# A change to a kernel

A Trainium2 kernel in raw Bass. Each change is traced through the code before it is run; then its result is given, and at the end why.

## The inputs

From the reference program:

~~~python
kernel_name = 'mk_decoder_preln_d1_seqx_r4_104d21'
~~~

The reference program's inputs, by name, type and shape:

~~~text
x: float32 [8, 512, 256]
ctx_1024: float32 [8, 512, 256]
mask_BxSxS2_ik1: int32 [8, 512, 512]
L0_attn_ln_g: float32 [256]
L0_attn_ln_b: float32 [256]
L0_attn_w_qkvb: float32 [256, 1024]
L0_attn_b_qkvb: float32 [1024]
L0_attn_w_out: float32 [256, 256]
L0_attn_b_out: float32 [256]
L0_xattn_gamma: float32 [256]
L0_xattn_beta: float32 [256]
L0_ffn_ln_g: float32 [256]
L0_ffn_ln_b: float32 [256]
L0_ffn_w1: float32 [1024, 256]
L0_ffn_w2: float32 [256, 1024]
~~~

## The kernel

This version passes the check below. Parts that the changes do not touch are left out, as marked.

~~~python
import math
from contextlib import ExitStack
import numpy as np
import concourse.bass as bass
from concourse import mybir
F32 = mybir.dt.float32
BF16 = mybir.dt.bfloat16
I32 = mybir.dt.int32
ALU = mybir.AluOpType
ACT = mybir.ActivationFunctionType
AX = mybir.AxisListType
P = 128
B, S, D = 8, 512, 256
NH, HD = 16, 16
NW = S // P
NT = B * NW
DC = D // P
FF = 1024
FC = FF // P
CT = 16
NCK = S // CT
CW = NH * CT
CONSTS = 16
SEED = float(0x5F3759DF)
SEG = 128
LN_EPS = 1e-5
NORM_EPS = 1e-6
NEG = -9000000000000000.0
ROUND = 12582912.0
BITS = 31
BLOCK = (18, 17)
SAMPLES, SAMPLE, SAMPLE_EVERY = (5, 8), 96, (96, 256)
EDGES = 4
# ... lines 34 to 40 stand in the diff
GROUPS = [(0, 2), (2, 4), (4, 6), (6, 7), (7, 8)]
ON_POOL = 28
GROUP_OF = [[b0 <= b < b1 for b0, b1 in GROUPS].index(True) for b, _ in ORDER]
LAST_OF = [max(n for n in range(NT) if GROUP_OF[n] == q) for q in range(len(GROUPS))]
def by_step(first):
    at = {}
    for q in range(len(GROUPS)):
        for k, n in enumerate(n for n in range(NT) if GROUP_OF[n] == q):
            at.setdefault(first[q] + k // 2, []).append(n)
# ... lines 50 to 62 left out
class Chain:
    def __init__(self, engine, sem):
        self.engine, self.sem, self.k = engine, sem, 0
    def issue(self, instruction):
        self.k += 1
        instruction.then_inc(self.sem, 1)
        return self.k
    def need(self, place):
        self.engine.wait_ge(self.sem, place)
    def __call__(self, instruction):
        self.need(self.issue(instruction))
    def restart(self):
        self.engine.sem_clear(self.sem)
        self.k = 0
def decoder(nc, x, ctx, mask, ln_g, ln_b, w_qkvb, b_qkvb, w_out, b_out, x_gamma, x_beta,
# ... lines 78 to 83 left out
    with ExitStack() as stack:
        def sb(name, shape, dt=F32):
            return stack.enter_context(nc.sbuf_tensor(name, shape, dt))
        def sem(name):
            return stack.enter_context(nc.semaphore(name))
        xs = sb("xs", [P, NT, D])
        ident = sb("ident", [P, P])
        ident_b = sb("ident_b", [P, P], BF16)
        ones = sb("ones", [P, P])
        stats = sb("stats", [P, NT, 6])
        mean = sb("mean", [P, NT])
        factors = sb("factors", [P, 2, NT])
        rstd, scale1 = factors[:, 0, :], factors[:, 1, :]
        shift1 = sb("shift1", [P, NT])
        tmp = [sb(f"tmp{k}", [P, NT]) for k in range(4)]
        scrap = [sb(f"scrap{k}", [P, D], BF16)[:, :] for k in range(2)]
        sums_of = sb("sums_of", [P, 4, NT])
        qr, qs, s1, s2 = (sums_of[:, k, :] for k in range(4))
        variances, newton = sums_of[:, 0:2, :], sums_of[:, 2:4, :]
        w1q = sb("w1q", [P, FC, D], BF16)
        w2q = sb("w2q", [P, DC, FF], BF16)
        w2t = w1q
        gam = sb("gam", [P, 2])
# ... lines 107 to 119 stand in the diff
        def take(n):
            at[0] += n
            assert at[0] <= ARENA
            return arena[:, at[0] - n:at[0]]
        y = arena[:, ARENA - NT * D:ARENA].rearrange("p (n d) -> p n d", n=NT)
        xc = y
        ctx_s = [take(NW * D).rearrange("p (k n) -> p k n", k=NW) for _ in range(2)]
        mask_s = [take(NW * S).bitcast(I32).rearrange("p (w n) -> p w n", w=NW) for _ in range(2)]
# ... lines 128 to 130 left out
        cbuf = take(NH * 48)
# ... lines 132 to 135 left out
        PR = take(1920)
# ... lines 137 to 141 left out
        sexp_flat, kexp_flat, wq_flat = take(NH * P), take(NH // 2 * P), take(DC * 4 * D)
        sexp = sexp_flat.rearrange("p (h n) -> p h n", h=NH)
        kexp = kexp_flat.rearrange("p (b n) -> p b n", b=NH // 2)
# ... lines 145 to 147 left out
        nT += [take(D).rearrange("p (c t) -> p c t", c=DC) for _ in range(2)]
        assert at[0] <= ARENA - NT * D, at[0]
        for c0, m0 in ((third, third + NW * D), (betas_at, betas_at + 4 * CW + NH * P)):
# ... lines 151 to 156 stand in the diff
        probT = [attn[0][:, (2 + k) * S:(3 + k) * S] for k in range(2)]
        posm = [kexp_flat[:, k * S:(k + 1) * S] for k in range(2)]
        xg_s, xb_s, fg_s, fb_s = (sexp_flat[:, k * D:(k + 1) * D] for k in range(4))
# ... lines 160 to 163 left out
        work = sb("work", [P, WORK])
# ... lines 165 to 178 left out
        rn_wide = take_work(CW)
        nrm = [take_work(NH) for _ in range(3)]
# ... lines 181 to 235 left out
        ps = [stack.enter_context(nc.psum_tensor(f"ps{k}", [P, 512], F32)) for k in range(4)]
        psG = stack.enter_context(nc.psum_tensor("psG", [P, 1024], F32))
        psX = stack.enter_context(nc.psum_tensor("psX", [P, 512], F32))
        psY = stack.enter_context(nc.psum_tensor("psY", [P, 512], F32))
        psT = [psG[:, 0:512], psG[:, 512:1024]]
        psO = [psX[:, 0:D], psY[:, 0:D]]
# ... lines 242 to 251 stand in the diff
            sem(n) for n in ("u_done ut_ready pre1 pre2 prod1 prod2 sexp_dve kt_ready rn_ready k_ready c_ready "
                             "x_done").split()]
        (sexp_act, upd_out, ust_ready, kexp_ready, att_out, kraw_ready, oT_ready, dq_ready, beta_ready, nT_ready, qe_ready,
         xn_ready, xr_ready) = [sem(n) for n in (
             "sexp_act upd_out ust_ready kexp_ready att_out kraw_ready oT_ready dq_ready beta_ready nT_ready qe_ready "
             "xn_ready xr_ready").split()]
        (s_mm, uT_mm, g1_mm, g2_mm, ret_mm, rn_T, att_mm, k_mm, q_mm, beta_mm, n_mm, o_mm, w_mm, xn_T) = [
            sem(n) for n in ("s_mm uT_mm g1_mm g2_mm ret_mm rn_T att_mm k_mm q_mm beta_mm n_mm o_mm w_mm "
                             "xn_T").split()]
        att_masked, xb_ready, seeded, half_masked, pool_chain = (sem(n) for n in "att_masked xb_ready seeded half_masked pool_chain".split())
        ctx_in = [sem(f"ctx_in{k}") for k in range(4)]
        (ctx_T, ctxT_ready, q_ready, q_T, qT_ready, logit_mm, logit_ready, prob_ready,
         prob_T, probT_ready, pv_ready, y_ready) = [sem(n) for n in (
             "ctx_T ctxT_ready q_ready q_T qT_ready logit_mm logit_ready prob_ready "
             "prob_T probT_ready pv_ready y_ready").split()]
        (hq_ready, hq_T, hqT_ready, up_mm, act_own, gabs,
         gr_ready, gc_ready, ga_ready, gd_ready, down_mm, out_ready, stored) = [sem(n) for n in (
             "hq_ready hq_T hqT_ready up_mm act_own gabs "
             "gr_ready gc_ready ga_ready gd_ready down_mm out_ready stored").split()]
        yn_ready, hr_ready, tok_mm, picked, cand_ready = [sem(n) for n in "yn_ready hr_ready tok_mm picked cand_ready".split()]
        (means_known, squares_known, q_known, yn_known, hn_known, hn_ready, xbeta_ready, y_scaled, x2_ready, h_scaled,
         h_ready, h_last, habs_ready, cand_taken) = [sem(n) for n in (
             "means_known squares_known q_known yn_known hn_known hn_ready xbeta_ready y_scaled x2_ready h_scaled "
             "h_ready h_last habs_ready cand_taken").split()]
        found = sem("found")
        part = [sem(f"part{k}") for k in range(2)]
        whole = [sem(f"whole{k}") for k in range(2)]
        slow_part = [sem(f"slow_part{k}") for k in range(2)]
        slow_whole = [sem(f"slow_whole{k}") for k in range(2)]
        slow_own = [sem(f"slow_own{k}") for k in range(2)]
        scale_ready = [sem(f"scale_ready{k}") for k in range(2)]
# ... lines 283 to 290 left out
        def context_bank(b, c):
            return ((ps[3][:, :], psG[:, 512:1024]), (ps[2][:, :], psX[:, :]))[b][c]
# ... lines 293 to 295 left out
        def turned_norms_bank(m):
            return psS if m < 2 else ps[1]
        def wraw_piece(p):
            return flat(wraw[p // 4])[:, p % 4 * 512:p % 4 * 512 + 512]
        def load_x(engine, k, b):
            first, last = X_GROUPS[k]
            rows = x[b:b + 1, first * CT:last * CT, :].rearrange("a (n t) d -> t (a n) d", t=CT)
# ... lines 303 to 309 stand in the diff
            for b in range(B):
                load_x(sp, 1, b)
            sp.dma_start(wo_s, w_out.rearrange("(c p) n -> p c n", p=P)).then_inc(wo_in, 16)
            sp.dma_start(bb_s, everywhere(b_out)).then_inc(wo_in, 16)
            for b in range(B):
                load_x(sp, 2, b)
            sp.dma_start(wraw[0], w1.rearrange("(c p) n -> p c n", p=P)).then_inc(wraw_in, 16)
            sp.dma_start(wraw[1], w2.rearrange("(c p) n -> p c n", p=P)).then_inc(wraw_in, 16)
# ... lines 318 to 320 left out
            for j in range(NCK):
# ... lines 322 to 326 left out
                if j == NCK - 2:
                    sp.wait_ge(ret_mm, NCK)
                    for t, vec in ((xg_s, x_gamma), (xb_s, x_beta), (fg_s, f_g), (fb_s, f_b)):
                        sp.dma_start(t[:, :], everywhere(vec)).then_inc(const_in, 16)
                if j == NCK - 1:
                    sp.wait_ge(u_done, NCK)
                    context(2)
                sp.wait_ge(x_done, j + 1)
                for b in range(B):
                    sp.dma_start(xs[c * CT:(c + 1) * CT, w * B + b, :], xc[b * CT:(b + 1) * CT, j, :]).then_inc(xs_in[w], 16)
            sp.wait_ge(o_mm, NCK)
# ... lines 338 to 348 left out
        def _(pool):
# ... lines 350 to 358 left out
            G.affine_select(out=blocks, in_=blocks, compare_op=ALU.is_ge, fill=0.0, base=HD - 1,
                            pattern=[[HD, NH // DC], [0, HD]], channel_multiplier=-1).then_inc(consts, 1)
            G.affine_select(out=ident[:, :], in_=ident[:, :], compare_op=ALU.not_equal, fill=1.0,
                            base=0, pattern=[[-1, P]], channel_multiplier=1).then_inc(consts, 1)
            pool.wait_ge(consts, 3)
            G.tensor_copy(ident_b[:, :], ident[:, :]).then_inc(consts, 1)
            G.memset(cbuf, 0.0).then_inc(consts, 1)
            for k in range(5):
                G.memset(padded[:, 2 * k, :], 0.0).then_inc(consts, 1)
            G.memset(kexp.rearrange("p b n -> p (b n)"), 0.0).then_inc(consts, 1)
            G.memset(sexp.rearrange("p h n -> p (h n)"), 0.0).then_inc(consts, 1)
            G.memset(ust.rearrange("p e n -> p (e n)"), 0.0).then_inc(consts, 1)
            G.memset(G3, 0.0).then_inc(consts, 1)
            pool.wait_ge(consts, 14)
            g3 = G3.rearrange("p (q t s) -> p q t s", t=2, s=4)
            for t in range(2):
                G.memset(g3[:, :, t, 2 + t], 1.0).then_inc(consts, 1)
            def mask_attention(j):
                pool.wait_ge(att_out, 4 * (j + 1))
                keys = attn[j % 2].rearrange("p (h t) -> p h t", h=NH)
                G.affine_select(out=keys, in_=keys, compare_op=ALU.is_ge, fill=0.0, base=0,
                                pattern=[[0, NH], [1, P]], channel_multiplier=-1).then_inc(half_masked, 1)
                pool.wait_ge(half_masked, j + 1)
                pairs = attn[j % 2].rearrange("p (h b t) -> p h b t", h=NH, t=CT)
                G.affine_select(out=pairs, in_=pairs, compare_op=ALU.is_ge, fill=0.0, base=0,
                                pattern=[[0, NH], [-CT, B], [0, CT]], channel_multiplier=1).then_inc(att_masked, 1)
            own = Chain(pool, pool_chain)
            def key_norms(m):
                pool.wait_ge(seeded, m + 1)
                ss, root, sqr = nrm
                for n in range(3):
                    own(G.tensor_tensor(sqr, root, root, ALU.mult))
                    own(G.tensor_tensor(sqr, sqr, ss, ALU.mult))
                    own(G.tensor_scalar(sqr, sqr, -0.5, 1.5, ALU.mult, ALU.add))
                    if n < 2:
                        own(G.tensor_tensor(root, root, sqr, ALU.mult))
                pool.wait_ge(rn_T, m)
                wide = [t.rearrange("p (h a) -> p h a", a=1).broadcast_to([P, NH, HD]) for t in (sqr, root)]
                G.tensor_tensor(rn_wide.rearrange("p (h d) -> p h d", d=HD), wide[0], wide[1], ALU.mult).then_inc(rn_ready, 1)
            def bounded_weights(p):
# ... lines 399 to 405 stand in the diff
                pool.wait_ge(u_done, j + 1)
                pool.wait_ge(xr_ready, j + 1)
                G.tensor_tensor(xc[:, j, :], xc[:, j, :], bb_s, ALU.add).then_inc(xb_ready, 1)
                mask_attention(j)
                if j + 3 < NCK:
                    key_norms(j + 3)
# ... lines 412 to 434 left out
            pool.wait_ge(const_in, 64)
# ... lines 436 to 447 left out
        def _(act):
# ... lines 449 to 479 left out
            def attention_out(j, r):
# ... lines 481 to 483 left out
                A.activation(attn[j % 2][:, r * 512:(r + 1) * 512], ps[(2, 0)[r % 2]][:, :], ACT.Copy).then_inc(att_out, 1)
            def keys(m):
                act.wait_ge(k_mm, m + 1)
                act.wait_ge(n_mm, m)
                for f in range(DC):
                    A.activation(kq[m % 4][:, f * P:(f + 1) * P], ps[1][:, f * P:(f + 1) * P], ACT.Identity,
                                 bias=bcol[:, DC + f:DC + f + 1])
                    last = A.activation(sq[:, f * P:(f + 1) * P], ps[1][:, f * P:(f + 1) * P], ACT.Square,
                                        bias=bcol[:, DC + f:DC + f + 1])
                last.then_inc(kraw_ready, 1)
            def outputs_turned(j):
                act.wait_ge(o_mm, j + 1)
                act.wait_ge(w_mm, j)
                A.activation(oT.rearrange("p (h t) -> p h t", t=CT),
                             psR[j % 2][:, :].rearrange("p (h k t) -> p h k t", k=2, t=CT)[:, :, 1], ACT.Copy, scale=-1.0).then_inc(oT_ready, 1)
            def queries(m):
                act.wait_ge(q_mm, m + 1)
                for f in range(DC):
                    last = A.activation(kq[m % 4][:, CW + f * P:CW + (f + 1) * P], ps[2][:, f * P:(f + 1) * P], ACT.Identity,
                                        bias=bcol[:, f:f + 1])
                last.then_inc(dq_ready, 1)
            def betas(m):
                act.wait_ge(beta_mm, m + 1)
                for f in range(DC):
                    last = A.activation(beta[m % 4][:, f * P:(f + 1) * P], ps[0][:, f * P:(f + 1) * P], ACT.Sigmoid,
                                        bias=bcol[:, 3 * DC + f:3 * DC + f + 1])
                last.then_inc(beta_ready, 1)
            def scaled_by_feature(m):
                act.wait_ge(xn_T, m + 1)
                for c in range(DC):
                    last = A.activation(nT[m % 4][:, c, :], ps[0][:, c * P:(c + 1) * P], ACT.Identity,
                                        bias=lnb_s[:, c:c + 1], scale=lng_s[:, c:c + 1])
                last.then_inc(nT_ready, 1)
            def queries_by_parity(j):
                act.wait_ge(att_mm, 4 * j)
                act.wait_ge(dq_ready, j + 1)
                for e in range(2):
                    last = A.activation(qe[:, :, e, :], kq[j % 4][:, CW:2 * CW].rearrange("p (f t) -> p f t", f=DC),
# ... lines 522 to 528 stand in the diff
                             bias=mean[:, i:i + 1], scale=scale1[:, i:i + 1]).then_inc(xn_ready, 1)
            def residual(j):
# ... lines 531 to 551 stand in the diff
                else:
                    act.wait_ge(abs_ready, p)
                A.activation(w1q[:, 0:2, :].rearrange("p c n -> p (c n)"), wraw_piece(p), ACT.Abs,
                             accum_out=wabs[:, p:p + 1]).then_inc(abs_ready, 1)
            def weights_rounded(p):
                act.wait_ge(factors_ready, 1)
                A.activation(wraw_piece(p), wraw_piece(p), ACT.Copy, scale=rgam[:, p // 4:p // 4 + 1],
                             bias=ROUND).then_inc(rounded, 1)
            def weights_ternary(p):
                act.wait_ge(bounded, p + 1)
# ... lines 562 to 570 stand in the diff
                    for p in range(4 * (j - 6), 4 * (j - 6) + 4):
                        weights_rounded(p)
                elif 8 <= j < 10:
                    for p in range(4 * (j - 8), 4 * (j - 8) + 4):
                        weights_ternary(p)
            def weights_turned(q):
                act.wait_ge(tern_T, q + 1)
                if q < 2:
                    A.activation(w1t[:, q, :], ps[q][:, :].bitcast(BF16), ACT.Copy).then_inc(tern_out, 1)
                else:
                    A.activation(flat(w2t[:, 4 * (q - 2):4 * (q - 2) + 4, :]), psT[q - 2].bitcast(BF16), ACT.Copy).then_inc(tern_out, 1)
            def row_sums(i):
# ... lines 583 to 586 left out
                A.activation(scrap[i % 2], xs[:, i, :], ACT.Copy, accum_out=s1[:, i:i + 1]).then_inc(act_own, 1)
            def row_means(w):
                act.wait_ge(act_own, (w + 1) * B)
                A.activation(qs[:, w * B:(w + 1) * B], s1[:, w * B:(w + 1) * B], ACT.Copy, scale=-1.0 / D).then_inc(means_known, 1)
            def row_squares(i):
# ... lines 592 to 594 left out
                A.activation(scrap[i % 2], xs[:, i, :], ACT.Square, bias=qs[:, i:i + 1],
                             accum_out=s2[:, i:i + 1]).then_inc(squares_known, 1)
# ... lines 597 to 626 left out
            def query(n):
# ... lines 628 to 632 left out
                A.activation(xn[n % 2][:, :], xs[:, i, :], ACT.Identity, bias=qs[:, i:i + 1],
                             scale=qr[:, i:i + 1]).then_inc(q_ready, 1)
            def query_turned(n):
# ... lines 636 to 638 left out
                A.activation(flat(nT[n % 2][:, :, :]), query_bank(n), ACT.Copy, scale=-1.0 / math.sqrt(D)).then_inc(qT_ready, 1)
            def softmax(n):
# ... lines 641 to 643 left out
                A.activation(prob[n % 2], logit[n % 2], ACT.Exp, bias=nmax[n % 4], scale=-1.0,
                             accum_out=psumr[n % 4]).then_inc(prob_ready, 1)
            def probabilities_turned(n):
# ... lines 647 to 649 left out
                A.activation(probT[n % 2], ps[prob_bank(n)][:, :], ACT.Copy).then_inc(probT_ready, 1)
            def attended_normed(n):
# ... lines 652 to 654 left out
                A.activation(y[:, i, :], y[:, i, :], ACT.Identity, bias=shift1[:, i:i + 1],
                             scale=rstd[:, i:i + 1]).then_inc(yn_ready, 1)
            def hidden_normed(n):
# ... lines 658 to 660 left out
                A.activation(y[:, i, :], xs[:, i, :], ACT.Identity, bias=shift1[:, i:i + 1],
                             scale=scale1[:, i:i + 1]).then_inc(hn_ready, 1)
            def hidden_abs(n):
# ... lines 664 to 667 left out
                    act.wait_ge(h_last, n - ON_POOL + 1)
                if n >= 8:
                    act.wait_ge(cand_taken, n - 7)
# ... lines 671 to 690 stand in the diff
                keys(m)
                scaled_by_feature(m + 1)
                normed_x(m + 2)
            act.wait_ge(biases_ready, 1)
            act.wait_ge(consts, CONSTS)
            for j in range(NCK + 1):
                m = j + 3
                if j >= 1 and exists(j):
                    state(j)
                if exists(j - 1):
                    updates_out(j - 1)
                if exists(j):
# ... lines 703 to 774 left out
            def gelu(i, f):
                n = i * FC + f
                act.wait_ge(up_mm, n + 1)
                A.activation(gT[:, n * 512:(n + 1) * 512], ps[n % 3][:, :], ACT.Gelu, scale=deq[:, 0:1]).then_inc(gabs, 1)
# ... lines 779 to 793 left out
            A.activation(two_g, two, ACT.Gelu, scale=deq[:, 0:1]).then_inc(cand_ready, 1)
            def scaled(u):
                A.activation(gT[:, u * FF:(u + 1) * FF], gT[:, u * FF:(u + 1) * FF], ACT.Copy,
                             scale=sq_s[:, 1:2], bias=ROUND).then_inc(gr_ready, 1)
            def quantised_gelu(u):
# ... lines 799 to 801 left out
                A.activation(gq[u // 4 % 2][:, u % 4 * FF:(u % 4 + 1) * FF], gT[:, u * FF:(u + 1) * FF], ACT.Copy,
                             bias=-ROUND).then_inc(ga_ready, 1)
# ... lines 804 to 812 left out
        def _(v):
            V = nc.vector
            own = Chain(v, dve)
            v.sem_inc(out_ready, C)
# ... lines 817 to 852 stand in the diff
                own(V.tensor_scalar(gam[:, :], wsum[:, :], 1.0 / (FF * D), 1e-5, ALU.mult, ALU.add))
                V.reciprocal(rgam[:, :], gam[:, :]).then_inc(factors_ready, 1)
            C16 = cbuf.rearrange("p (h s) -> p h s", s=48)[:, :, 0:CT]
# ... lines 856 to 858 left out
            def solve(j, between):
                g2h = G2.rearrange("p (h a n) -> p h a n", a=2, n=16)
                g3h = G3.rearrange("p (h a n) -> p h a n", a=4, n=8)
                g4h = G4.rearrange("p (h a) -> p h a", a=8)
                for t in range(1, CT):
                    if t % 4 == 3:
                        continue
                    if t % 2:
                        own(V.tensor_tensor(red[:, 0:NH], g4h[:, :, t // 2], C16[:, :, t - 1], ALU.mult))
                        own(V.tensor_tensor(C16[:, :, t], C16[:, :, t], red[:, 0:NH], ALU.add))
                    elif t % 4 == 2:
                        a = t // 4
                        part = prod[:, 0:NH * 8].rearrange("p (h t s) -> p h t s", t=2, s=4)
                        own(V.tensor_tensor(part, g3h[:, :, a].rearrange("p h (t s) -> p h t s", s=4),
                                            C16[:, :, 4 * a:4 * a + 4].rearrange("p h (a s) -> p h a s", a=1).broadcast_to([P, NH, 2, 4]),
                                            ALU.mult))
                        last = V.tensor_reduce(C16[:, :, t:t + 2], part, AX.X, ALU.add)
                        if t == CT - 2:
                            last.then_inc(u_done, 1)
                            v.wait_ge(u_done, j + 1)
                        else:
                            own(last)
                    else:
                        n, a = (8, 0) if t == 8 else (4, t // 8)
                        src = g1 if n == 8 else g2h[:, :, a].rearrange("p h (t s) -> p h t s", s=4)
                        part = prod[:, 0:NH * n * n].rearrange("p (h t s) -> p h t s", t=n, s=n)
                        sums = red[:, 0:NH * n].rearrange("p (h t) -> p h t", t=n)
                        own(V.tensor_tensor(part, src,
                                            C16[:, :, t - n:t].rearrange("p h (a s) -> p h a s", a=1).broadcast_to([P, NH, n, n]),
                                            ALU.mult))
                        own(V.tensor_reduce(sums, part, AX.X, ALU.add))
                        own(V.tensor_tensor(C16[:, :, t:t + n], C16[:, :, t:t + n], sums, ALU.add))
                    for work_on, m in between.get(t, ()):
                        work_on(m)
            def keys_normed(m):
# ... lines 894 to 926 left out
            def far_products(m):
# ... lines 928 to 932 left out
            def near_products(m):
                v.wait_ge(g2_mm, m)
                for n, first in ((4, 1024), (2, 1536)):
                    key = kq[m % 4][:, 0:CW].rearrange("p (q t) -> p q t", t=2 * n)
                    V.tensor_tensor(PR[:, first:first + 16 * 8 * n].rearrange("p (q t s) -> p q t s", t=n, s=n),
                                    over_s(key[:, :, n:2 * n], n), over_t(key[:, :, 0:n], n), ALU.mult)
                key = kq[m % 4][:, 0:CW].rearrange("p (q t) -> p q t", t=2)
                V.tensor_tensor(PR[:, 1792:1920], key[:, :, 1], key[:, :, 0], ALU.mult).then_inc(prod2, 1)
            def state(j):
                v.wait_ge(s_mm, j)
                v.wait_ge(ret_mm, j)
                for r in range(2):
                    rows = slice(32 * r, 32 * r + 32)
                    last = V.tensor_tensor(sexp[rows, :, 32 * r:32 * r + 32], psS[rows, :].rearrange("p (h n) -> p h n", n=32),
                                           block16[rows, 32 * r:32 * r + 32].rearrange("p (a n) -> p a n", a=1).broadcast_to([32, NH, 32]),
                                           ALU.mult)
                last.then_inc(sexp_dve, 1)
            def key_norms(m):
                v.wait_ge(n_mm, m + 1)
                v.wait_ge(rn_ready, m)
                ss, root, _ = nrm
                squares = ps[1][:, 0:NH]
                own(V.tensor_scalar(squares, squares, -1.0, NORM_EPS * NORM_EPS, ALU.mult, ALU.max))
# ... lines 956 to 961 stand in the diff
            def start_chunk(m):
                v.wait_ge(ret_mm, m + 1)
                v.wait_ge(upd_out, m)
                for f in range(DC):
                    heads = slice(f * B, (f + 1) * B)
                    last = V.scalar_tensor_tensor(C16[:, heads],
                                                  psR[m % 2][:, :].rearrange("p (h k t) -> p h k t", k=2, t=CT)[:, heads, 0],
                                                  bcol[:, 2 * DC + f:2 * DC + f + 1],
# ... lines 970 to 972 left out
            def x_added(j):
                v.wait_ge(w_mm, j + 1)
                v.wait_ge(xb_ready, j + 1)
                V.tensor_tensor(xc[:, j, :], xc[:, j, :], ps[2][:, 0:D], ALU.add).then_inc(x_done, 1)
# ... lines 977 to 982 left out
            def moments(cols, gain, floor):
                a, b, c, e = (cols(stats[:, :, k]) for k in (1, 4, 2, 5))
                total, apart, var = (cols(T[k]) for k in range(3))
# ... lines 986 to 992 left out
            def last_stats():
                v.wait_ge(xs_in[3], 16 * B * 8)
                for i in range(3 * B, NT):
                    done = own.issue(V.bn_stats(stats[:, i, :], xs[:, i, :]))
                own.need(done)
            def last_norms():
                def cols(t):
                    return t[:, 3 * B:NT]
                total, var = moments(cols, 1.0, LN_EPS)
# ... lines 1002 to 1006 left out
            def attended_norms(q):
                cols = group_columns(q)
                total, var = moments(cols, 1.0, LN_EPS)
                rsqrt(cols(rstd), var, cols(T[3]))
                V.scalar_tensor_tensor(cols(shift1), total, -0.5, cols(rstd), ALU.mult, ALU.mult).then_inc(yn_known, 1)
            def hidden_norms(q):
                cols = group_columns(q)
                total, var = moments(cols, 1.0 + LN_EPS, LN_EPS * LN_EPS)
# ... lines 1015 to 1037 left out
            def residual_stats(n):
# ... lines 1039 to 1047 left out
                own(V.bn_stats(stats[:, i, :], xs[:, i, :]))
# ... lines 1049 to 1054 left out
            def hidden_largest(n):
                v.wait_ge(habs_ready, n + 1)
                for s in range(2):
                    last = V.max(cand[:, (2 * n + s) * 8:(2 * n + s) * 8 + 8], habs[n % 8][:, s * SEG:(s + 1) * SEG])
# ... lines 1059 to 1086 stand in the diff
                    updates_turned(j)
                if j == 0:
                    near_products(1)
                if exists(j + 1):
                    scale_far(j + 1)
                if j == NCK:
                    masked(0)
                    masked(1)
                    least(0)
                    masked(2)
                    least(1)
                if exists(j - 1):
# ... lines 1099 to 1104 stand in the diff
                    key_norms(j + 3)
                if j == 5:
                    ternary_factors()
                if exists(j + 1):
                    scale_near(j + 1)
                if exists(j + 2):
                    far_products(j + 2)
# ... lines 1112 to 1120 stand in the diff
            own.restart()
            v.wait_ge(const_in, 64)
            for n in range(STEPS):
# ... lines 1124 to 1180 left out
            def narrowed(k, n_cand, hi, lo):
                values, n_kept = cand[:, 0:n_cand], n_cand // KEPT * 8
                c_f = c_i[:, :].bitcast(F32)
                for s in range(SAMPLES[k]):
                    first = s * SAMPLE_EVERY[k]
                    done = own.issue(V.max(ranks[:, 8 * s:8 * s + 8], cand[:, first:first + SAMPLE]))
# ... lines 1187 to 1189 left out
                if k == 0:
                    own.issue(V.memset(ones_b, 1.0))
                    for e in range(8):
                        done = own.issue(V.memset(places[:, e:e + 1], e + 1.0))
# ... lines 1194 to 1206 left out
                total = psX[:, 0:EDGES]
# ... lines 1208 to 1215 left out
                for s in range(n_cand // KEPT):
                    done = own.issue(V.max(kept[:, 8 * s:8 * s + 8], cand2[:, s * KEPT:(s + 1) * KEPT]))
                own.issue(V.tensor_tensor(quarter0, bounds[:, 1:2], bounds[:, 0:1], ALU.subtract))
                own.need(own.k)
                for e in range(3):
                    done = own.issue(V.tensor_scalar(quarter[0][:, e:e + 1], quarter0, 0.25, None, ALU.mult))
# ... lines 1222 to 1224 left out
                for r in range(ROUNDS[k]):
# ... lines 1226 to 1228 left out
                    for e in range(3):
                        V.tensor_scalar(marks[e][:, 0:n_kept], kept_k, trial[r % 2][:, e:e + 1], None, ALU.is_ge, ALU.add,
                                        accum_out=shares[:, e:e + 1]).then_inc(part[k], 1)
# ... lines 1232 to 1384 left out
        def _(pe):
# ... lines 1386 to 1415 left out
            def near_gram(m):
                pe.wait_ge(prod2, m + 1)
                pe.wait_ge(pre1, m + 1)
                M.matmul(psG[:, 0:512], block16[:, :], PR[:, 1024:1536], start=True, stop=True)
                M.matmul(psG[:, 512:896], block16[:, :], PR[:, 1536:1920], start=True, stop=True).then_inc(g2_mm, 1)
            def far_gram(m, f):
                pe.wait_ge(prod1, m + 1)
                pe.wait_ge(pre2, m)
                M.matmul(psG[:, f * 512:(f + 1) * 512], block16[:, :], PR[:, f * 512:(f + 1) * 512],
                         start=True, stop=True).then_inc(g1_mm, 1)
# ... lines 1426 to 1438 left out
            def norms_turned(m):
                pe.wait_ge(rn_ready, m + 1)
                pe.wait_ge(k_ready, m)
                if m == 8:
                    pe.wait_ge(factors_ready, 1)
                for f in range(DC):
                    last = M.transpose(turned_norms_bank(m)[:, f * P:(f + 1) * P], rn_wide[:, f * P:(f + 1) * P], ident[:, :])
                last.then_inc(rn_T, 1)
# ... lines 1447 to 1460 left out
            def project(out, m, s, sem):
                for f in range(DC):
                    first = s * D + f * P
# ... lines 1464 to 1471 left out
            def betas(m):
                project(ps[0], m, 3, beta_mm)
# ... lines 1474 to 1478 left out
            def values(m):
                into = psR[m % 2][:, :].rearrange("p (f b k t) -> p f k b t", f=DC, k=2, t=CT)
                for f in range(DC):
                    first = 2 * D + f * P
# ... lines 1483 to 1545 left out
            def logits(n):
                b, _ = ORDER[n]
                pe.wait_ge(ctxT_ready, PIECES[b + 1])
                pe.wait_ge(qT_ready, n + 1)
                if n == 0:
                    pe.wait_ge(k_ready, NCK)
                elif n == 2:
                    pe.wait_ge(ust_ready, NCK)
# ... lines 1554 to 1558 left out
            def probabilities(n):
                pe.wait_ge(prob_ready, n + 1)
                if n == 1:
                    pe.wait_ge(x_done, NCK)
                elif n >= 2:
                    pe.wait_ge(probT_ready, n - 1)
                for u in range(NW):
                    last = M.transpose(ps[prob_bank(n)][:, u * P:(u + 1) * P], prob[n % 2][:, u * P:(u + 1) * P], ident[:, :])
                last.then_inc(prob_T, 1)
            def attend(n):
                b, _ = ORDER[n]
# ... lines 1570 to 1572 left out
                for u in range(NW):
                    last = M.matmul(psO[n % 2], probT[n % 2][:, u * P:(u + 1) * P], ctx_s[b % 4][:, u, :],
                                    start=u == 0, stop=u == NW - 1)
                last.then_inc(pv_ready, 1)
# ... lines 1577 to 1585 stand in the diff
                queries(m)
                betas(m)
                keys(m)
                turn(m + 1)
                if m == 0:
                    key_sums(0)
            norms_turned(0)
# ... lines 1593 to 1603 stand in the diff
            pe.wait_ge(consts, CONSTS)
            pe.wait_ge(wo_in, 32)
            for j in range(NCK + 1):
                m = j + 3
                if exists(j - 1):
                    if j - 1 < NCK - 1:
                        state(j - 1)
                if j >= 1 and exists(j):
                    near_gram(j)
                    retrieval(j)
                if exists(j - 1):
                    updates_turned(j - 1)
                if j == NCK:
# ... lines 1617 to 1619 left out
                    context_whole(1, 1)
                    pe.wait_ge(ctxT_ready, 4)
                for f in range(2):
# ... lines 1623 to 1632 stand in the diff
                    pe.wait_ge(att_out, 4 * j + 3)
                    queries(m)
                    pe.wait_ge(att_out, 4 * j + 4)
                    betas(m)
                    keys(m)
                if exists(j - 1):
                    mixed(j - 1, m)
                if exists(j + 1):
                    if exists(j - 1):
# ... lines 1642 to 1681 left out
            def quantile(k):
# ... lines 1683 to 1691 left out
                columns = (tops[:, 0:1], tops[:, 1:2], top2[:, 1:2]) if k == 0 else (tops[:, 0:1], top2[:, 1:2])
# ... lines 1693 to 1722 left out
            def up_by_token(i, f):
# ... lines 1724 to 1726 left out
                for c in range(DC):
                    first = c * 512 + r * P
# ... lines 1729 to 1744 left out
            for n in range(NT):
# ... lines 1746 to 1751 left out
                for f in range(FC):
                    first = f * 512 + r * P
# ... lines 1754 to 1771 left out
~~~

## The check

Each version is built for the chip and then run in the instruction-level simulator with its race detector on. The run must end, and the outputs must be finite and agree with the reference within bounds. A version can fail by a data race, a semaphore race, a deadlock, NaN or inf, wrong values, a read of memory that it has not written, or a refusal by the build. The simulator fills memory that was never written with NaN and refuses most reads of bytes that still belong to an earlier tile.

## Change 1, to the kernel above

~~~diff
--- before.py
+++ after.py
@@ -34,7 +34,12 @@
 KEPT = 64
 ROUNDS = (5, 4)
 NB = NT // 4
-X_GROUPS = [(0, 2), (2, 8), (8, NCK)]
+X_GROUPS = [(0, 4), (4, 8), (8, NCK)]
+WARM = 24
+STAT_GROUPS = [(0, 4), (4, 8), (8, 12), (12, 18), (18, NCK)]
+STATS_AT = {0: (8, 12), 3: (12, 18), 5: (18, 20), 7: (20, 24), 8: (24, 28), 9: (28, NCK)}
+MOMENTS_AT = {1: 2, 4: 3, 10: 4}
+FACTORS_AT = {2: 2, 6: 3, 11: 4}
 ORDER = [(0, 0), (0, 1), (0, 2), (1, 0), (1, 1), (1, 2), (0, 3), (1, 3)] + [(b, w) for b in range(2, B) for w in range(NW)]
 PIECES = [0, 2] + [4 * b - 4 for b in range(2, B + 1)]
 LAST = [max(n for n in range(NT) if ORDER[n][0] == b) for b in range(B)]
@@ -107,13 +112,13 @@
         wabs = sb("wabs", [P, 8])
         wsum = sb("wsum", [P, 2])
         rgam = sb("rgam", [P, 2])
-        lng_s = sb("lng_s", [P, DC])
-        lnb_s = sb("lnb_s", [P, DC])
+        columns = sb("columns", [P, 6 * DC])
+        lng_s, lnb_s, bcol = columns[:, 0:DC], columns[:, DC:2 * DC], columns[:, 2 * DC:6 * DC]
+        floors = sb("floors", [P, 2, 4])
         xn = [sb(f"xn{k}", [P, D]) for k in range(2)]
         nT = [sb(f"nT{k}", [P, DC, P]) for k in range(2)]
         parity = sb("parity", [P, 2])
         nparity = sb("nparity", [P, 2])
-        bcol = sb("bcol", [P, 4 * DC])
         ARENA = NT * FF
         arena = sb("arena", [P, ARENA])
         at = [0]
@@ -151,6 +156,7 @@
             ctx_s.append(arena[:, c0:c0 + NW * D].rearrange("p (k n) -> p k n", k=NW))
             mask_s.append(arena[:, m0:m0 + NW * S].bitcast(I32).rearrange("p (w n) -> p w n", w=NW))
         ctxT = [wq_flat[:, k * DC * S:(k + 1) * DC * S].rearrange("p (c n) -> p c n", c=DC) for k in range(2)]
+        vector_rows = PR[0:6 * DC, 0:P]
         logit = [PR[:, k * S:(k + 1) * S] for k in range(2)]
         nmax, psumr, rsum = ([PR[:, 2 * S + 4 * e + k:2 * S + 4 * e + k + 1] for k in range(4)] for e in range(3))
         prob = [attn[0][:, k * S:(k + 1) * S] for k in range(2)]
@@ -242,10 +248,11 @@
         tok_ps = [ps[3], psX, psY]
         psS, psR = ps[3], [psX, psY]
         (consts, dve, pool_own, tern_ready, tern_T, tern_out, abs_ready, abs_sum,
-         stat_ready, biases_ready, factors_ready, rounded, bounded, x_sums) = [sem(n) for n in (
+         stat_ready, biases_ready, factors_ready, rounded, bounded) = [sem(n) for n in (
              "consts dve pool_own tern_ready tern_T tern_out abs_ready abs_sum "
-             "stat_ready biases_ready factors_ready rounded bounded x_sums").split()]
-        w_in, ln_in, bias_in, wo_in, wraw_in, const_in = (sem(n) for n in "w_in ln_in bias_in wo_in wraw_in const_in".split())
+             "stat_ready biases_ready factors_ready rounded bounded").split()]
+        w_in, vec_in, vec_T, vec_ready, wo_in, wraw_in, const_in = (
+            sem(n) for n in "w_in vec_in vec_T vec_ready wo_in wraw_in const_in".split())
         x_in = [sem(f"x_in{k}") for k in range(len(X_GROUPS))]
         xs_in = [sem(f"xs_in{k}") for k in range(4)]
         (u_done, ut_ready, pre1, pre2, prod1, prod2, sexp_dve, kt_ready, rn_ready, k_ready, c_ready, x_done) = [
@@ -303,7 +310,7 @@
             engine.dma_start(xc[b * CT:(b + 1) * CT, first:last, :], rows).then_inc(x_in[k], 16)
         @block.sync
         def _(sp):
-            for b in range(B // 2):
+            for b in range(5):
                 load_x(sp, 0, b)
             for c in range(DC):
                 sp.dma_start(wq_s[:, c, :], w_qkvb[c * P:(c + 1) * P, :]).then_inc(w_in, 16)
@@ -399,7 +406,7 @@
                 pool.wait_ge(rounded, p + 1)
                 t = wraw_piece(p)
                 G.tensor_scalar(t, t, ROUND + 1.0, ROUND - 1.0, ALU.min, ALU.max).then_inc(bounded, 1)
-            for m in range(3):
+            for m in (1, 2):
                 key_norms(m)
             pool.wait_ge(wo_in, 32)
             for j in range(NCK):
@@ -522,7 +529,7 @@
                                         ACT.Copy, scale=nparity[:, e:e + 1])
                 last.then_inc(qe_ready, 1)
             def normed_x(i):
-                act.wait_ge(stat_ready, [a <= i < b for a, b in X_GROUPS].index(True) + 1)
+                act.wait_ge(stat_ready, [a <= i < b for a, b in STAT_GROUPS].index(True) + 1)
                 if i >= 2:
                     act.wait_ge(xn_T, i - 1)
                 A.activation(xn[i % 2][:, :], xc[:, i, :], ACT.Identity,
@@ -531,21 +538,6 @@
                 act.wait_ge(xn_ready, j + 1)
                 A.activation(xc[:, j, :], xc[:, j, :], ACT.Identity,
                              bias=shift1[:, j:j + 1], scale=rstd[:, j:j + 1]).then_inc(xr_ready, 1)
-            x_moments = Chain(act, x_sums)
-            def input_moments(k):
-                first = 8 * (k + 1)
-                if k == 0:
-                    act.wait_ge(x_in[2], 16 * B)
-                for i in range(first, first + 8):
-                    if x_moments.k >= 2:
-                        x_moments.need(x_moments.k - 1)
-                    done = x_moments.issue(A.activation(scrap[i % 2], xc[:, i, :], ACT.Copy, accum_out=mean[:, i:i + 1]))
-                x_moments.need(done)
-                x_moments(A.activation(mean[:, first:first + 8], mean[:, first:first + 8], ACT.Copy, scale=-1.0 / D))
-                for i in range(first, first + 8):
-                    x_moments.need(x_moments.k - 1)
-                    x_moments.issue(A.activation(scrap[i % 2], xc[:, i, :], ACT.Square, bias=mean[:, i:i + 1],
-                                                 accum_out=rstd[:, i:i + 1]))
             def weights_summed(p):
                 if p == 0:
                     act.wait_ge(wraw_in, 32)
@@ -562,9 +554,7 @@
                 A.activation(flat((w1q, w2q)[p // 4][:, :, :])[:, p % 4 * 512:p % 4 * 512 + 512], wraw_piece(p), ACT.Copy,
                              bias=-ROUND).then_inc(tern_ready, 1)
             def early_work(j):
-                if j < 3:
-                    input_moments(j)
-                elif j < 5:
+                if 3 <= j < 5:
                     for p in range(4 * (j - 3), 4 * (j - 3) + 4):
                         weights_summed(p)
                 elif 6 <= j < 8:
@@ -671,20 +661,17 @@
                 A.activation(habs[n % 8], y[:, w * B + b, :], ACT.Abs).then_inc(habs_ready, 1)
             def exists(i):
                 return 0 <= i < NCK
-            for b in range(B // 2, B):
+            for k, vec in enumerate((ln_g, ln_b, b_qkvb)):
+                act.dma_start(vector_rows[DC * k:DC * k + vec.shape[0] // P, :],
+                              vec.rearrange("(c p) -> c p", p=P)).then_inc(vec_in, 16)
+            for b in range(5, B):
                 load_x(act, 0, b)
-            for c in range(DC):
-                act.dma_start(lng_s[:, c:c + 1], ln_g[c * P:(c + 1) * P].rearrange("(p a) -> p a", a=1)).then_inc(ln_in, 16)
-                act.dma_start(lnb_s[:, c:c + 1], ln_b[c * P:(c + 1) * P].rearrange("(p a) -> p a", a=1)).then_inc(ln_in, 16)
-            for c in range(4 * DC):
-                act.dma_start(bcol[:, c:c + 1], b_qkvb[c * P:(c + 1) * P].rearrange("(p a) -> p a", a=1)).then_inc(bias_in, 16)
             act.wait_ge(consts, 1)
             A.activation(deq[:, 0:1], ones[:, 0:1], ACT.Sigmoid)
             normed_x(0)
-            act.wait_ge(ln_in, 64)
+            act.wait_ge(vec_ready, 1)
             scaled_by_feature(0)
             normed_x(1)
-            act.wait_ge(bias_in, 128)
             for m in range(3):
                 queries(m)
                 betas(m)
@@ -817,36 +804,51 @@
             T = [t[:, 0:NT] for t in tmp]
             def seed(dst, t):
                 own(V.tensor_scalar(dst.bitcast(I32), t.bitcast(I32), -0.5, SEED, ALU.mult, ALU.add))
+            def newton_step(dst, t, m):
+                own(V.tensor_tensor(m, dst, dst, ALU.mult))
+                own(V.scalar_tensor_tensor(m, m, -0.5, t, ALU.mult, ALU.mult))
+                own(V.scalar_tensor_tensor(dst, m, 1.5, dst, ALU.add, ALU.mult))
             def rsqrt(dst, t, m):
                 seed(dst, t)
                 for _ in range(3):
-                    own(V.tensor_tensor(m, dst, dst, ALU.mult))
-                    own(V.scalar_tensor_tensor(m, m, -0.5, t, ALU.mult, ALU.mult))
-                    own(V.scalar_tensor_tensor(dst, m, 1.5, dst, ALU.add, ALU.mult))
-            def input_factors(n0, n1, total, gain, squares):
-                t, f, m = (ap[:, :, n0:n1] for ap in (variances, factors, newton))
-                for e, (by, floor) in enumerate(((1.0, LN_EPS), (1.0 + LN_EPS, LN_EPS * LN_EPS))):
-                    own.issue(V.tensor_scalar(t[:, e, :], squares, by / D, floor, ALU.mult, ALU.add))
-                own.need(own.k)
-                rsqrt(f, t, m)
-                mu, sh, rs, both = mean[:, n0:n1], shift1[:, n0:n1], rstd[:, n0:n1], scale1[:, n0:n1]
-                own.issue(V.scalar_tensor_tensor(sh, total, gain, rs, ALU.mult, ALU.mult))
-                own.issue(V.scalar_tensor_tensor(mu, total, gain, both, ALU.mult, ALU.mult))
-                V.tensor_scalar(rs, rs, 1.0, None, ALU.add).then_inc(stat_ready, 1)
-                own.need(own.k)
+                    newton_step(dst, t, m)
             def input_stats(n0, n1):
                 for n in range(n0, n1):
                     own.issue(V.bn_stats(stats[:, n, :], xc[:, n, :]))
+            def input_variances(k):
+                n0, n1 = STAT_GROUPS[k]
+                a, b, c, e = (stats[:, n0:n1, i] for i in (1, 4, 2, 5))
+                total, apart, squares = (T[i][:, n0:n1] for i in range(3))
+                t = root_of(k)
                 own.need(own.k)
-                a, b, c, e = (stats[:, n0:n1, k] for k in (1, 4, 2, 5))
-                total, apart, squares = (T[k][:, n0:n1] for k in range(3))
                 own.issue(V.tensor_tensor(total, a, b, ALU.add))
                 apart_known = own.issue(V.tensor_tensor(apart, a, b, ALU.subtract))
                 own.issue(V.tensor_tensor(squares, c, e, ALU.add))
                 own.need(apart_known)
                 own(V.tensor_tensor(apart, apart, apart, ALU.mult))
                 own(V.scalar_tensor_tensor(squares, apart, 0.25 * D, squares, ALU.mult, ALU.add))
-                input_factors(n0, n1, total, -0.5, squares)
+                for e, (by, floor) in enumerate(((1.0, LN_EPS), (1.0 + LN_EPS, LN_EPS * LN_EPS))):
+                    if k == 0:
+                        own.issue(V.scalar_tensor_tensor(t[:, e, :], squares, by / D, floors[:, e, :], ALU.mult, ALU.add))
+                    else:
+                        own.issue(V.tensor_scalar(t[:, e, :], squares, by / D, floor, ALU.mult, ALU.add))
+                own.need(own.k)
+                seed(factors[:, :, n0:n1], t)
+            def root_of(k):
+                n0, n1 = STAT_GROUPS[k]
+                if k < 2:
+                    return psS[:, 16 * k:16 * k + 2 * (n1 - n0)].rearrange("p (e n) -> p e n", e=2)
+                return variances[:, :, n0:n1]
+            def input_step(k):
+                n0, n1 = STAT_GROUPS[k]
+                newton_step(factors[:, :, n0:n1], root_of(k), newton[:, :, n0:n1])
+            def input_factors(k):
+                n0, n1 = STAT_GROUPS[k]
+                total, mu, sh, rs, both = (t[:, n0:n1] for t in (T[0], mean, shift1, rstd, scale1))
+                own.issue(V.scalar_tensor_tensor(sh, total, -0.5, rs, ALU.mult, ALU.mult))
+                own(V.scalar_tensor_tensor(rs, rs, 1.0, ones[:, 0:n1 - n0], ALU.mult, ALU.add))
+                V.scalar_tensor_tensor(mu, total, -0.5, both, ALU.mult, ALU.mult).then_inc(stat_ready, 1)
+                own.need(own.k)
             def ternary_factors():
                 v.wait_ge(abs_sum, 1)
                 own(V.tensor_reduce(wsum[:, :], ps[1][:, 32:40].rearrange("p (k n) -> p k n", k=2), AX.X, ALU.add))
@@ -956,6 +958,16 @@
                 own.issue(V.tensor_copy(ss, squares))
                 own(V.tensor_scalar(root.bitcast(I32), squares.bitcast(I32), -0.5, SEED, ALU.mult, ALU.add))
                 v.sem_inc(seeded, 1)
+            def first_root():
+                ss, root, sqr = nrm
+                for n in range(3):
+                    own(V.tensor_tensor(sqr, root, root, ALU.mult))
+                    own(V.scalar_tensor_tensor(sqr, sqr, -0.5, ss, ALU.mult, ALU.mult))
+                    if n < 2:
+                        own(V.scalar_tensor_tensor(root, sqr, 1.5, root, ALU.add, ALU.mult))
+                wide = [t.rearrange("p (h a) -> p h a", a=1).broadcast_to([P, NH, HD]) for t in (sqr, root)]
+                V.scalar_tensor_tensor(rn_wide.rearrange("p (h d) -> p h d", d=HD), wide[0], 1.5, wide[1],
+                                       ALU.add, ALU.mult).then_inc(rn_ready, 1)
             def keys_turned(m):
                 v.wait_ge(kexp_ready, m)
                 V.transpose(kt, kq[m % 4][:, 0:CW]).then_inc(kt_ready, 1)
@@ -1059,28 +1071,44 @@
                 last.then_inc(cand_taken, 1)
             def exists(i):
                 return 0 <= i < NCK
-            for k in range(2):
-                v.wait_ge(x_in[k], 16 * B)
-                input_stats(*X_GROUPS[k])
-            v.wait_ge(consts, CONSTS)
+            for e, floor in enumerate((LN_EPS, LN_EPS * LN_EPS)):
+                own(V.memset(floors[:, e, :], floor))
+            v.wait_ge(vec_T, 1)
+            V.tensor_copy(columns[:, :], ps[2][:, 0:6 * DC]).then_inc(vec_ready, 1)
+            v.wait_ge(vec_ready, 1)
+            v.wait_ge(consts, 3)
             heads_of = ident[:, :].rearrange("p (h e d) -> p e h d", e=2, d=HD)
             for e in range(2):
                 own(V.tensor_reduce(parity[:, e:e + 1], heads_of[:, e], AX.XY, ALU.add))
             own(V.tensor_scalar(nparity[:, :], parity[:, :], -1.0, None, ALU.mult))
             v.sem_inc(biases_ready, 1)
-            v.wait_ge(bias_in, 16 * 4 * DC)
+            v.wait_ge(x_in[0], 16 * B)
+            input_stats(0, 4)
+            input_variances(0)
+            for _ in range(3):
+                input_step(0)
+            input_factors(0)
+            v.wait_ge(x_in[1], 16 * B)
+            input_stats(4, 8)
+            input_variances(1)
             key_norms(0)
+            first_root()
+            input_step(1)
+            v.wait_ge(consts, CONSTS)
             keys_normed(0)
             far_products(0)
+            near_products(0)
             key_norms(1)
-            near_products(0)
             scale_far(0)
             keys_turned(0)
+            input_step(1)
+            input_step(1)
+            input_factors(1)
             scale_near(0)
             start_chunk(0)
             for j in range(NCK + 1):
                 if j == 0:
-                    solve(0, {4: ((keys_normed, 1), (far_products, 1), (key_norms, 2)), 12: ((keys_normed, 2),)})
+                    solve(0, {1: ((key_norms, 2),), 4: ((keys_normed, 1), (far_products, 1)), 12: ((keys_normed, 2),)})
                 elif exists(j):
                     solve(j, {4: ((keys_normed, j + 2),)} if exists(j + 2) else {})
                 if exists(j) and j < NCK - 1:
@@ -1099,6 +1127,16 @@
                     x_added(j - 1)
                 if exists(j + 1) and j + 1 < NCK - 1:
                     keys_turned(j + 1)
+                if j in STATS_AT:
+                    if j == 0:
+                        v.wait_ge(x_in[2], 16 * B)
+                    input_stats(*STATS_AT[j])
+                if j in MOMENTS_AT:
+                    input_variances(MOMENTS_AT[j])
+                if j in FACTORS_AT:
+                    for _ in range(3):
+                        input_step(FACTORS_AT[j])
+                    input_factors(FACTORS_AT[j])
                 if exists(j + 1):
                     state(j + 1)
                 if exists(j + 3):
@@ -1112,9 +1150,6 @@
                 if exists(j + 2):
                     near_products(j + 2)
                 if exists(j + 1):
-                    if j == 2:
-                        v.wait_ge(x_sums, 3 * 17)
-                        input_factors(8, NCK, mean[:, 8:NCK], 1.0, rstd[:, 8:NCK])
                     if j + 1 == NCK - 1:
                         early_norms()
                     start_chunk(j + 1)
@@ -1577,9 +1612,13 @@
             def exists(i):
                 return 0 <= i < NCK
             pe.wait_ge(consts, 1)
-            for _ in range(42):
+            for _ in range(16):
                 M.matmul(psY[:, 0:P], ones[:, :], ones[:, :], start=True, stop=True)
             pe.wait_ge(consts, 4)
+            pe.wait_ge(vec_in, 48)
+            M.transpose(ps[2][:, 0:6 * DC], vector_rows, ident[0:6 * DC, 0:6 * DC]).then_inc(vec_T, 1)
+            for _ in range(WARM):
+                M.matmul(psY[:, 0:P], ones[:, :], ones[:, :], start=True, stop=True)
             turn(0)
             pe.wait_ge(w_in, 16 * DC)
             for m in range(2):
@@ -1593,11 +1632,11 @@
             key_sums(1)
             values(0)
             queries(2)
-            betas(2)
             far_gram(0, 0)
             far_gram(0, 1)
+            betas(2)
+            near_gram(0)
             keys(2)
-            near_gram(0)
             norms_turned(1)
             key_sums(2)
             turn(3)
@@ -1623,10 +1662,14 @@
                     if exists(j):
                         attention(j, 2 * f)
                         attention(j, 2 * f + 1)
-                    if exists(j + 1):
+                    if exists(j + 1) and j >= 1:
                         far_gram(j + 1, f)
-                    if f == 0 and exists(j + 2):
+                    if f == 0 and exists(j + 2) and j >= 1:
                         norms_turned(j + 2)
+                if j == 0:
+                    far_gram(1, 0)
+                    far_gram(1, 1)
+                    norms_turned(2)
                 if exists(j - 1):
                     outputs(j - 1)
                 if exists(m):
~~~

### Trace

1. The hunks in order.
- Constants: `X_GROUPS` becomes (0,4),(4,8),(8,32); `STAT_GROUPS`, `STATS_AT`, `MOMENTS_AT`, `FACTORS_AT`, `WARM` are new.
- Buffers: `columns` [128,12] holds `lng_s`, `lnb_s`, `bcol`; `floors` [128,2,4] is new; `vector_rows` is `PR[0:12, 0:128]`.
- Semaphores: `x_sums`, `ln_in`, `bias_in` go; `vec_in`, `vec_T`, `vec_ready` come.
- SP loads five batches of group 0, ACT the other three.
- Ahead of its main loop, Pool runs `key_norms` for 1 and 2 only.
- ACT: `normed_x` indexes `STAT_GROUPS`; `input_moments` is removed; three row DMAs replace the column DMAs.
- DVE: input statistics are split into variances, steps and factors, with roots for groups 0 and 1 in `psS`; `first_root` is new; the prologue and the loop are reordered.
- PE: a transpose into `ps[2]`, 16 + 24 warm matmuls, `near_gram(0)` ahead of `keys(2)`, and chunk 1's far grams and `norms_turned(2)` moved to after attention at j = 0.

2. Vector rows. The destinations are rows 0:2, 2:4 and 4:12, since `b_qkvb` has 4·256 = 1024 elements. That fills all 12 rows, and three DMAs give 48, the value in `pe.wait_ge(vec_in, 48)`. The transpose of [12,128] against `ident[0:12, 0:12]` gives [128,12] in `ps[2]`, and PE has waited for consts 4, after the identity. DVE copies after `vec_T`. ACT reads `lng_s` only after `vec_ready`. PR is rewritten by `far_products(0)`, which DVE issues after its own `v.wait_ge(vec_T, 1)`, so the transpose has finished with those bytes.

3. Is `ident` complete for DVE at `consts, 3`? Pool itself waits for 3 before `G.tensor_copy(ident_b...)`. From there the count is ident_b 4, cbuf 5, padded 10, kexp 11, sexp 12, ust 13, G3 14, and two more make 16. So 3 covers the identity. `keys_normed(0)` still comes after `v.wait_ge(consts, CONSTS)`.

4. Group loads. `x_in[0]` and `x_in[1]` each get 8·16 = 128; SP's 5 and ACT's 3 cover group 0. The removed `x_in[2]` wait on ACT is replaced by DVE's at j = 0. Statistics for 8..11 come at j = 0, moments at 1, factors at 2, and ACT is held by `stat_ready` 3. Groups 3 and 4 follow at j = 6 and 11, with ranges 12-18 and 18-32 covered by `STATS_AT`. `stat_ready` rises in group order.

5. Group 0's arithmetic. `floors` is written with waits. `t` is `psS[:, 0:8]`, viewed as [128,2,4]. The fp32 writes to PSUM are legal, and `newton_step` passes only `t` from PSUM, with `m` in SBUF, so there is one PSUM input. `input_factors(0)` finishes before the first norms are made: DVE reads `psS[:, 0:8]` for the last time before `key_norms(0)`.

6. Group 1's arithmetic. `root_of(1)` is `psS[:, 16:24]`. `input_variances(1)` writes it. Then DVE issues
`key_norms(0)`, `first_root()`, `input_step(1)`,
and later `input_step(1)` twice more after `keys_turned(0)`. Each step reads `t` in `scalar_tensor_tensor(m, m, -0.5, t, ...)`. Who else writes that bank in this span?

7. `psS` is `ps[3]`, and `turned_norms_bank(m)` returns `psS` for m < 2. PE's `norms_turned(0)` runs `M.transpose(turned_norms_bank(m)[:, f * P:(f + 1) * P], ...)`, so columns 0:128 and 128:256, which contain 16:24. Its waits are `rn_ready >= 1` and `k_ready >= 0`; the second holds at once.

8. `first_root` ends in an op with `.then_inc(rn_ready, 1)`. That is all PE needs, and DVE's next instructions are the three of `input_step(1)`. The middle one reads `psS[:, 16:24]`. Does anything make PE wait for it? The printed waits of `norms_turned(0)` need nothing DVE increments after `first_root`. So TensorE's write of bank 3 and DVE's read of the same bytes are unordered. The Trainium skill's PSUM page says a TensorE write and a VectorE read of one bank and quadrant at once raise a collision, with no arbitration.

9. The two later steps follow `keys_normed(0)`, which consumes the transposed norms, so by then `t` holds norm data in place of variances. `norms_turned(1)` writes the bank again, after `k_ready` 1, which leaves it unordered with those steps too. Factors of chunks 4..7 would be wrong even with a lucky first step.

10. `first_root` otherwise: `nrm` is written by DVE's `key_norms(0)` with waits. `key_norms(1)` needs `rn_ready` 1, raised by DVE's last read of `nrm`. Pool's `key_norms(1)` waits for `seeded` 2 and `rn_T` 1, so its write of `rn_wide` follows PE's read.

11. Progress of the prologue. DVE's `key_norms(1)` needs `n_mm` 2, from `key_sums(1)`, ahead of the far grams on PE. `near_gram(0)` needs `prod2` and `pre1`, which DVE gives without needing `keys(2)`. `key_norms(2)` at t = 1 needs `n_mm` 3; PE reaches `key_sums(2)` after `norms_turned(1)`, whose `k_ready` 1 and `rn_ready` 2 come earlier. PE's `far_gram(1)` at j = 0 needs `far_products(1)`, issued at t = 4 of the solve. No cycle appears.

12. Forecast: the build and the first statistics are expected to go through; then bank `ps[3]` is written by `norms_turned(0)` while `input_step(1)` reads group 1's variances from it. This is met in the prologue, ahead of any wrong output, and should be reported as a data race.

Verdict before the run: it fails with a data race (chance of passing: 4 in 100).

### Result

The version failed with a data race.

~~~text
PsumBankConflict: PSUM bank conflict (core 0): DVE READ(ps3) and the earlier PE WRITE(ps3) both use PSUM bank 3, partitions 0-31, and nothing orders them: the earlier instruction is PE instruction #75 and engine DVE is only synchronized with PE instructions through #59.
Prior Instruction I-10378 :  PE Matmult out=[dt.float32@ps3_set+128:[[512, 128], [1, 128]]] in=[dt.float32@ident_set:[[128, 128], [1, 128]], dt.float32@work_set+7552:[[7900, 128], [1, 128]]] start_tensor_calc=True stop_tensor_calc=True is_transpose=True tile_size=(128, 128) tile_position=(0, 0)  update:S[rn_T]++1
Current Instruction I-4709 : DVE TensorScalarPtr wait:S[dve]>=52 out=[dt.float32@sums_of_set+68:[[128, 128], [32, 2], [1, 4]]] in=[dt.float32@sums_of_set+68:[[128, 128], [32, 2], [1, 4]], -0.5, dt.float32@ps3_set+16:[[512, 128], [1, 8]]] op0=AluOpType.mult reverse0=False op1=AluOpType.mult reverse1=False apply_transpose=False is_tensor_scalar_addr=False is_scalar_tensor_tensor=True is_tensor_tensor_scan=False negate_second_output=False  update:S[dve]++1
~~~

## Trying a fix

Steps 7 to 9 found this. PE instruction #75, which increments `rn_T`, is a `norms_turned(0)` transpose from column 128 of `ps3`; DVE's I-4709 is the middle instruction of `input_step(1)`, reading `ps3` from column 16. DVE is synchronized with PE only through #59.

~~~diff
--- before.py
+++ after.py
@@ -837,6 +837,6 @@
             def root_of(k):
                 n0, n1 = STAT_GROUPS[k]
-                if k < 2:
-                    return psS[:, 16 * k:16 * k + 2 * (n1 - n0)].rearrange("p (e n) -> p e n", e=2)
+                if k == 0:
+                    return psS[:, 0:2 * (n1 - n0)].rearrange("p (e n) -> p e n", e=2)
                 return variances[:, :, n0:n1]
             def input_step(k):
~~~

Group 1 now keeps its variances in columns 4:8 of `variances`, in SBUF and disjoint from `newton`, so none of its three steps touches `ps3`. Group 0 may stay there, since `first_root` raises `rn_ready` after its last read. No space or semaphore count changes. The remaining risk is a second fault hidden behind this one, in the reordered prologue or at j = 0, where several waits rest on left-out lines. Chance of passing: 77 in 100.

The patched version passed the check.

The pass confirms that the conflict is gone and that no fault behind it shows in the simulator; the patched version was not run on a chip. The patch cures the fault: group 1's variances are no longer in a bank that TensorE writes. It adds no wait and gives up only the change's PSUM placement of that group; group 0 keeps `psS`.

## Why change 1 failed

The deciding rule is the bank rule, from the message and the Trainium skill's PSUM page: two engines in one bank and quadrant must be ordered, even at different columns. On a chip a collision gives bad reads, and the two later steps can read norms in place of variances. Before the change these variances lay in the SBUF tile `variances`, which TensorE cannot write.

The trace in hindsight. The forecast was right. Steps 7 and 8 decided it: `norms_turned(0)` is released by the very increment after which DVE goes on to read `psS`.

The DVE chain recounts to the message's 52: 40 places through `input_variances(1)`, 3 in `key_norms(0)`, 8 in `first_root` and 1 in the step. So it is the first `input_step(1)` that was caught.

The message names the half at columns 128:256, whereas step 8 argued from the half that overlaps 16:24; both are in bank 3.

Step 9's claim that `keys_normed(0)` consumes the turned norms, and step 11's sources of `n_mm` and `pre1`, rest on left-out lines. The failing run stopped before step 9's further fault; the patched version lacks it, since only group 0's roots stay in `psS`, and their last read comes before `rn_ready` is first raised. The pass bears out the opening loads, identity count and prologue progress of steps 2, 3, 4 and 11 in the simulator.

To carry over. When scratch moves from SBUF into a PSUM bank, list every access by another engine to that bank, at any column, in the 32-partition quadrants that the scratch uses, warm-up matmuls included. For each one, find the waits that order it before or after the scratch's reads and writes.
